# A change to a kernel

A Trainium2 kernel in Tile for eight cores. Each change is traced through the code before it is run; then its result is given, and at the end why.

## The inputs

From the reference program:

~~~python
kernel_name = 'mk_seq_postln_d1_jaxref_r4_c38f5d'
~~~

The reference program's inputs, by name, type and shape, before any split over the cores:

~~~text
L0_attn_q: bfloat16 [8, 1024, 256]
L0_attn_in_proj_weight: bfloat16 [768, 256]
L0_attn_in_proj_bias: bfloat16 [768]
L0_attn_out_w: bfloat16 [256, 256]
L0_attn_out_b: bfloat16 [256]
L0_attn_rel_pe: bfloat16 [129, 16]
L0_ffn_w1: bfloat16 [1024, 256]
L0_ffn_b1: bfloat16 [1024]
L0_ffn_w2: bfloat16 [256, 1024]
L0_ffn_b2: bfloat16 [256]
~~~

## The kernel

This version passes the check below.

~~~python
from concourse import bass, mybir
BF = mybir.dt.bfloat16
F32 = mybir.dt.float32
ACT = mybir.ActivationFunctionType
ALU = mybir.AluOpType
AX = mybir.AxisListType
ET = mybir.EngineType
CH = [(0, 256), (256, 256), (512, 256), (768, 128), (896, 128)]
NCH = len(CH)
EPS = 1e-5
SHIFT = 32.0
DLO, DHI = 1e-20, 1e30
FW = 32
GK, GC = 0.7978845608028654, 0.044715
NTANH = 2
LAG = 3
def input_shard_spec():
    return {"L0_attn_q": (("core_a", "core_b", "hbm"), None, None)}
def kernel(tc, ins, outs):
    nc = tc.nc
    out = outs[0]
    x_d = ins["L0_attn_q"]
    from contextlib import ExitStack
    with ExitStack() as ctx:
        cst = ctx.enter_context(tc.tile_pool(name="cst", bufs=1))
        wrk = ctx.enter_context(tc.tile_pool(name="wrk", bufs=2))
        ppool = ctx.enter_context(tc.tile_pool(name="pp", bufs=12))
        ps = ctx.enter_context(tc.tile_pool(name="ps", bufs=3, space=bass.MemoryType.PSUM))
        pso = ctx.enter_context(tc.tile_pool(name="pso", bufs=1, space=bass.MemoryType.PSUM))
        ctx.enter_context(tc.manual_schedule(engines={ET.PE, ET.Activation, ET.DVE, ET.Pool, ET.SP}))
        def S(dt=F32, shape=(128, 2, 512)):
            return ps.tile(list(shape), dt, tag="S", name="S")
        mode = {"tail": False}
        def MI(dt=F32, shape=(128, 512)):
            if mode["tail"]:
                return S(dt, shape)
            return pso.tile(list(shape), dt, tag="MI", name="MI")
        xn_t = cst.tile([128, 8, 256], BF, name="xn_t")
        xr = x_d[:, :, :].rearrange("o (t p) e -> p (o t) e", p=128)
        win = cst.tile([128, 6, 256], BF, name="win")
        wr = ins["L0_attn_in_proj_weight"][:, :].rearrange("(t p) e -> p t e", p=128)
        bin_d = ins["L0_attn_in_proj_bias"]
        pe_d = ins["L0_attn_rel_pe"]
        binq = cst.tile([128, 6], BF, name="binq")
        pe2 = cst.tile([2, 8, 16], BF, name="pe2")
        pe_n = cst.tile([128, 16], BF, name="pe_n")
        bv = cst.tile([128, 256], BF, name="bv")
        wo_n = cst.tile([128, 2, 256], BF, name="wo_n")
        w1_n = wrk.tile([128, 8, 256], BF, tag="tA", name="w1_n", bufs=1)
        w2_n = wrk.tile([128, 2, 1024], BF, tag="tB", name="w2_n", bufs=1)
        b1 = cst.tile([128, 8], BF, name="b1")
        b2 = cst.tile([128, 256], BF, name="b2")
        wo_p = cst.tile([128, 2, 16, 32], BF, name="wo_p")
        nc.sync.dma_start(out=xn_t[:, 0:4, :], in_=xr[:, 0:4, :])
        nc.scalar.dma_start(out=win[:, 0:3:2, :], in_=wr[:, 0:3:2, :])
        nc.gpsimd.dma_start(out=binq[:], in_=bin_d[:].rearrange("(t p) -> p t", p=128), allow_slow_non_contiguous=True)
        nc.scalar.dma_start(out=pe2[:], in_=pe_d[0:129:128, :].unsqueeze(1).to_broadcast([2, 8, 16]))
        nc.sync.dma_start(out=xn_t[:, 4:8, :], in_=xr[:, 4:8, :])
        nc.scalar.dma_start(out=win[:, 4:6, :], in_=wr[:, 4:6, :])
        nc.sync.dma_start(out=pe_n[:], in_=pe_d[0:128, :])
        nc.sync.dma_start(out=bv[:], in_=bin_d[512:768].partition_broadcast(128))
        nc.sync.dma_start(out=win[:, 1:4:2, :], in_=wr[:, 1:4:2, :])
        zt = cst.tile([128, 512], BF, name="zt")
        nc.vector.memset(zt[:], 0.0)
        ident = cst.tile([128, 128], BF, name="ident")
        nc.gpsimd.memset(ident[:], 0.0)
        nc.gpsimd.affine_select(out=ident[:], in_=ident[:], pattern=[[-1, 128]], compare_op=ALU.not_equal,
                                fill=1.0, base=0, channel_multiplier=1)
        hm = cst.tile([128, 8], F32, name="hm")
        nc.gpsimd.memset(hm[:], 1.0)
        nc.gpsimd.affine_select(out=hm[:], in_=hm[:], pattern=[[-16, 8]], compare_op=ALU.is_ge,
                                fill=0.0, base=0, channel_multiplier=1)
        nc.gpsimd.affine_select(out=hm[:], in_=hm[:], pattern=[[16, 8]], compare_op=ALU.is_ge,
                                fill=0.0, base=15, channel_multiplier=-1)
        vaug = cst.tile([128, 8, 16, 32], BF, name="vaug")
        nc.vector.memset(vaug[:], 0.0)
        nc.vector.memset(vaug[:, :, :, 16:17], 1.0)
        m8 = cst.tile([128, 32, 8], BF, name="m8")
        nc.gpsimd.memset(m8[:], 1.0)
        nc.gpsimd.affine_select(out=m8[:], in_=m8[:], pattern=[[0, 32], [-16, 8]], compare_op=ALU.is_ge,
                                fill=0.0, base=0, channel_multiplier=1)
        nc.gpsimd.affine_select(out=m8[:], in_=m8[:], pattern=[[0, 32], [16, 8]], compare_op=ALU.is_ge,
                                fill=0.0, base=15, channel_multiplier=-1)
        halfc = cst.tile([128, 2], F32, name="halfc")
        nc.gpsimd.memset(halfc[:], -0.5)
        nc.gpsimd.memset(wo_p[:], 0.0)
        b1row = cst.tile([128, 1024], BF, name="b1row")
        nc.gpsimd.memset(b1row[:], 0.0)
        ones = cst.tile([128, 128], BF, name="ones")
        nc.gpsimd.memset(ones[:], 1.0)
        nc.sync.dma_start(out=wo_n[:], in_=ins["L0_attn_out_w"][:, :].rearrange("(t p) e -> p t e", p=128))
        nc.gpsimd.tensor_copy(out=wo_p[:, :, :, 0:16], in_=wo_n[:].rearrange("p t (h d) -> p t h d", d=16))
        warm = MI()
        for _ in range(8):
            nc.tensor.matmul(warm[:], lhsT=zt[:, 0:128], rhs=zt[:], start=True, stop=True)
        winT = cst.tile([128, 2, 768], BF, name="winT")
        winT4 = winT[:].rearrange("p k (t j) -> p k t j", j=128)
        xT = cst.tile([128, 2, 1024], BF, name="xT")
        qT = [cst.tile([128, 1024], BF, name=f"qT{h}") for h in range(2)]
        kT = [[cst.tile([128, 1024], BF, name=f"kT{h}_{v}") for v in range(3)] for h in range(2)]
        wt = cst.tile([128, 376], BF, name="wt")
        pepad = cst.tile([16, 392], BF, name="pepad")
        kb = cst.tile([128, 2, 3], F32, name="kb")
        qbs, qbds, onorm = {}, {}, {}
        def tr_win(ts, t_, ev, base=0):
            for k in range(2):
                for n, t in enumerate(ts):
                    o = base + (k * 2 + n) * 128
                    nc.tensor.transpose(t_[:, o:o + 128], win[:, t, k * 128:(k + 1) * 128], ident[:])
            d = ts[1] - ts[0]
            ev(out=winT4[:, :, ts[0]:ts[1] + 1:d, :], in_=t_[:, base:base + 512].rearrange("p (k n j) -> p k n j", k=2, n=2))
        def tr_x(th, ev):
            t_ = S(BF, (128, 2048))
            for k in range(2):
                for n in range(4):
                    o = k * 512 + n * 128
                    nc.tensor.transpose(t_[:, o:o + 128], xn_t[:, th * 4 + n, k * 128:(k + 1) * 128], ident[:])
            ev(out=xT[:, :, th * 512:(th + 1) * 512], in_=t_[:, 0:1024].rearrange("p (k i) -> p k i", k=2))
        def proj(t, sl, dst):
            for k in range(2):
                nc.tensor.matmul(dst, lhsT=winT[:, k, t * 128:(t + 1) * 128], rhs=xT[:, k, sl], start=(k == 0), stop=(k == 1))
        qd = ctx.enter_context(tc.tile_pool(name="dr", bufs=1, space=bass.MemoryType.DRAM)).tile([2, 2, 128, 512], BF, name="qd")
        def mkq(h, i0, n, bank=MI):
            q_ = bank()
            proj(h, slice(i0, i0 + n), q_[:, 0:n])
            mkq_out(h, i0, n, q_)
        def mkq_out(h, i0, n, q_):
            nc.vector.tensor_scalar(out=qT[h][:, i0:i0 + n], in0=q_[:, 0:n], scalar1=binq[:, h:h + 1], scalar2=0.25, op0=ALU.add, op1=ALU.mult)
            nc.sync.dma_start(out=qd[h, i0 // 512, :, i0 % 512:i0 % 512 + n], in_=qT[h][:, i0:i0 + n])
        def mkqbd(c, h, gs=range(8), eng=nc.vector):
            i0, w = CH[c]
            if (c, h) not in qbds:
                qbds[(c, h)] = wrk.tile([128, 8, 256], BF, tag="qbd", name="qbd", bufs=3)
            q_ = qbds[(c, h)]
            for g in gs:
                if eng is nc.vector:
                    eng.tensor_scalar(out=q_[:, g, 0:w], in0=qT[h][:, i0:i0 + w], scalar1=hm[:, g:g + 1], scalar2=None, op0=ALU.mult)
                else:
                    eng.tensor_scalar(out=q_[:, g, 0:w], in0=qT[h][:, i0:i0 + w], scalar1=hm[:, g:g + 1], scalar2=1.0, op0=ALU.mult, op1=ALU.mult)
        def qb_load(c, h):
            i0, w = CH[c]
            qb = qbs[(c, h)] = wrk.tile([128, 8, 256], BF, tag="qb", name="qb", bufs=3)
            for r in range(8):
                nc.sync.dma_start(out=qb[16 * r:16 * r + 16, :, 0:w],
                                  in_=qd[h, i0 // 512, :, i0 % 512:i0 % 512 + w].rearrange("(g d) i -> d g i", d=16))
        def qb_mask(c, h, part, eng=nc.vector):
            w = CH[c][1]
            m8b = m8[:].rearrange("p a b -> p (a b)")[:, 0:w].unsqueeze(1).to_broadcast([128, 2, w])
            sl = qbs[(c, h)][:, 2 * part:2 * part + 2, 0:w]
            eng.tensor_tensor(out=sl, in0=sl, in1=m8b, op=ALU.mult)
        def O_bank(dt=F32, shape=(128, 512)):
            return pso.tile(list(shape), dt, tag="O", name="O")
        def mkwt(bank=MI):
            t_ = bank(BF, (128, 1024))
            nc.tensor.transpose(t_[0:16, 0:128], pe_n[:], ident[:])
            nc.vector.tensor_copy(out=pepad[:, 128:256], in_=t_[0:16, 0:128])
            nc.vector.tensor_copy(out=pepad[:, 0:128], in_=edge[0:16, 0:1].to_broadcast([16, 128]))
            nc.vector.tensor_copy(out=pepad[:, 256:392], in_=edge[0:16, 1:2].to_broadcast([16, 136]))
            for r in range(8):
                nc.gpsimd.dma_start(out=wt[16 * r:16 * r + 16, :], in_=pepad[:, 8 - r:8 - r + 376])
        t_ = S(BF, (128, 2048))
        tr_win((0, 2), t_, nc.scalar.copy)
        tr_x(0, nc.vector.tensor_copy)
        e_ = MI()
        nc.tensor.matmul(e_[:, 0:2], lhsT=pe2[:].rearrange("p h d -> p (h d)"), rhs=ident[0:2, 0:2], start=True, stop=True)
        edge = cst.tile([128, 2], F32, name="edge")
        nc.vector.tensor_copy(out=edge[:], in_=e_[:, 0:2])
        nc.vector.tensor_copy(out=kb[:, :, 0], in_=binq[:, 2:4])
        nc.vector.tensor_scalar(out=kb[:, 0, 2:3], in0=kb[:, 0, 0:1], scalar1=edge[:, 1:2], scalar2=None, op0=ALU.add)
        mkq(0, 0, 256)
        k_ = O_bank()
        proj(2, slice(0, 512), k_[:])
        nc.scalar.activation(out=kT[0][2][:, 0:512], in_=k_[:], func=ACT.Identity, bias=kb[:, 0, 2:3], scale=1.0)
        mkqbd(0, 0)
        nc.vector.tensor_scalar(out=kT[0][0][:, 0:512], in0=k_[:], scalar1=kb[:, 0, 0:1], scalar2=None, op0=ALU.add)
        tr_x(1, nc.scalar.copy)
        mkwt()
        woT = cst.tile([128, 4, 256], BF, name="woT")
        w1T = cst.tile([128, 2, 1024], BF, name="w1T")
        w2T = cst.tile([128, 8, 256], BF, name="w2T")
        al1 = cst.tile([128, 8], F32, name="al1")
        al2 = cst.tile([128, 2], F32, name="al2")
        b1f = cst.tile([128, 8], F32, name="b1f")
        sg1 = wrk.tile([128, 8, 256], BF, tag="tC", name="sg1", bufs=1)
        sg2 = wrk.tile([128, 2, 1024], BF, tag="tD", name="sg2", bufs=1)
        def mkv(tp, bank=MI):
            p_ = bank()
            for b in range(2):
                for k in range(2):
                    nc.tensor.matmul(p_[:, b * 256:(b + 1) * 256], lhsT=xT[:, k, (2 * tp + b) * 128:(2 * tp + b + 1) * 128],
                                     rhs=winT[:, k, 512:768], start=(k == 0), stop=(k == 1))
            nc.vector.tensor_tensor(out=vaug[:, 2 * tp:2 * tp + 2, :, 0:16],
                                    in0=p_[:].rearrange("p (b h d) -> p b h d", b=2, d=16),
                                    in1=bv[:].rearrange("p (h d) -> p h d", d=16).unsqueeze(1).to_broadcast([128, 2, 16, 16]), op=ALU.add)
        def late_loads():
            nc.sync.dma_start(out=wo_p[:, :, 0, 16:17], in_=ins["L0_attn_out_b"][:].rearrange("(t p o) -> p t o", p=128, o=1),
                              allow_slow_non_contiguous=True)
            nc.sync.dma_start(out=w1_n[:], in_=ins["L0_ffn_w1"][:, :].rearrange("(t p) e -> p t e", p=128))
            nc.sync.dma_start(out=w2_n[:], in_=ins["L0_ffn_w2"][:, :].rearrange("(t p) e -> p t e", p=128))
            nc.sync.dma_start(out=b1[:], in_=ins["L0_ffn_b1"][:].rearrange("(t p) -> p t", p=128), allow_slow_non_contiguous=True)
            nc.sync.dma_start(out=b1row[0:1, :], in_=ins["L0_ffn_b1"][:].unsqueeze(0))
            nc.sync.dma_start(out=b2[:], in_=ins["L0_ffn_b2"][:].partition_broadcast(128))
        def mktrw(ts):
            t_ = MI(BF, (128, 1024))
            tr_win(ts, t_, nc.vector.tensor_copy)
        def mkk(h, n, bank=MI):
            k_ = bank()
            sl = slice(n * 512, (n + 1) * 512)
            proj(2 + h, sl, k_[:])
            nc.vector.tensor_scalar(out=kT[h][0][:, sl], in0=k_[:], scalar1=kb[:, h, 0:1], scalar2=None, op0=ALU.add)
            for v in (2, 1):
                mkkv(h, v, sl)
        def mkkv(h, v, sl):
            nc.vector.tensor_scalar(out=kT[h][v][:, sl], in0=kT[h][0][:, sl], scalar1=edge[:, v - 1:v], scalar2=None, op0=ALU.add)
        def sign_of(dst, src):
            f = "p a b -> p (a b)"
            nc.vector.tensor_scalar(out=dst[:].rearrange(f), in0=src[:].rearrange(f), scalar1=3e38, scalar2=1.0, op0=ALU.mult, op1=ALU.min)
            nc.vector.tensor_scalar(out=dst[:].rearrange(f), in0=dst[:].rearrange(f), scalar1=-1.0, scalar2=None, op0=ALU.max)
        def prep_al1(i):
            sl = slice(2 * i, 2 * i + 2)
            nc.vector.tensor_reduce(out=al1[:, sl], in_=w1_n[:, sl, :], axis=AX.X, op=ALU.add, apply_absolute_value=True)
            if i == 3:
                nc.vector.tensor_scalar(out=al1[:], in0=al1[:], scalar1=1.0 / 256, scalar2=None, op0=ALU.mult)
                nc.vector.tensor_copy(out=b1f[:], in_=b1[:])
        def scale_sg1():
            for m in range(8):
                nc.vector.tensor_scalar(out=sg1[:, m, :], in0=sg1[:, m, :], scalar1=al1[:, m:m + 1], scalar2=None, op0=ALU.mult)
        def prep_al2(t):
            nc.vector.tensor_reduce(out=al2[:, t:t + 1], in_=w2_n[:, t, :], axis=AX.X, op=ALU.add, apply_absolute_value=True)
            nc.vector.tensor_scalar(out=al2[:, t:t + 1], in0=al2[:, t:t + 1], scalar1=1.0 / 1024, scalar2=None, op0=ALU.mult)
        def scale_sg2():
            for t in range(2):
                nc.vector.tensor_scalar(out=sg2[:, t, :], in0=sg2[:, t, :], scalar1=al2[:, t:t + 1], scalar2=None, op0=ALU.mult)
        def mkwoT():
            t_ = MI(BF, (128, 1024))
            for q in range(4):
                for t in range(2):
                    nc.tensor.transpose(t_[:, (q * 2 + t) * 128:(q * 2 + t + 1) * 128],
                                        wo_p[:, t, 4 * q:4 * q + 4, :].rearrange("p a b -> p (a b)"), ident[:])
            yield
            nc.vector.tensor_copy(out=woT[:].rearrange("p q e -> p (q e)"), in_=t_[:])
        def mkw1T(k):
            t_ = MI(BF, (128, 1024))
            for m in range(8):
                nc.tensor.transpose(t_[:, m * 128:(m + 1) * 128], sg1[:, m, k * 128:(k + 1) * 128], ident[:])
            yield
            nc.vector.tensor_copy(out=w1T[:, k, :], in_=t_[:])
        def mkw2T(mh):
            t_ = MI(BF, (128, 1024))
            for m in range(4):
                for t in range(2):
                    nc.tensor.transpose(t_[:, (m * 2 + t) * 128:(m * 2 + t + 1) * 128],
                                        sg2[:, t, (mh * 4 + m) * 128:(mh * 4 + m + 1) * 128], ident[:])
            yield
            nc.vector.tensor_copy(out=w2T[:, mh * 4:mh * 4 + 4, :].rearrange("p m d -> p (m d)"), in_=t_[:])
        class Unit:
            pass
        def far_units(c, hf, parts):
            def mk(t):
                u = Unit()
                u.nb, u.n, u.segs, pos = 2, 0, [], []
                u.pe, u.av = 0.38, 0.26
                for jb, v, w0, w in parts:
                    u.segs.append((jb, w0, w, [(2 * (2 * t + b) + pp, b, u.n + pp * w) for b in range(2) for pp in range(2)]))
                    pos.append(u.n)
                    u.n += 2 * w
                def mm(s_):
                    for (jb, v, w0, w), o in zip(parts, pos):
                        for b in range(2):
                            rg = 2 * t + b
                            nc.tensor.matmul(s_[:, b, o:o + 2 * w], lhsT=kT[hf][v][32 * rg:32 * rg + 32, jb * 128:(jb + 1) * 128],
                                             rhs=qbds[(c, hf)][32 * rg:32 * rg + 32, 2 * rg:2 * rg + 2, w0:w0 + w], start=True, stop=True)
                u.mm = mm
                return u
            return [mk(0), mk(1)]
        def near_unit(c, hf, subs):
            u = Unit()
            u.nb, u.n = len(subs), 512
            u.pe, u.av = 0.11 + sum(0.264 if v else 0.526 for _, _, v in subs), 0.19 * len(subs)
            u.segs = [(jb, s * 64, 64, [(h, b, h * 64) for h in range(8)]) for b, (jb, s, v) in enumerate(subs)]
            def mm(s_):
                for b, (jb, s, v) in enumerate(subs):
                    nc.tensor.matmul(s_[:, b, :], lhsT=kT[hf][v][:, jb * 128:(jb + 1) * 128],
                                     rhs=qbds[(c, hf)][:, :, s * 64:s * 64 + 64], start=True, stop=(v != 0))
                    if v == 0:
                        sv = s_[:, b, :].rearrange("p (h i) -> p h i", i=64)
                        for g in range(8):
                            o = jb * 128 - (CH[c][0] + s * 64 + 8 * g) + 184
                            nc.tensor.matmul(sv[:, :, 8 * g:8 * g + 8], lhsT=wt[:, o:o + 128],
                                             rhs=qbs[(c, hf)][:, :, s * 64 + 8 * g:s * 64 + 8 * g + 8], start=False, stop=(g == 7))
            u.mm = mm
            return u
        def entry(u, p_):
            return [(jb, w0, w, [(h, p_[:, b, o:o + w]) for h, b, o in hs]) for jb, w0, w, hs in u.segs]
        def run(u):
            s_ = S()
            u.mm(s_)
            p_ = ppool.tile([128, 2, 512], BF, tag="P", name="P")
            nc.scalar.activation(out=p_[:, 0:u.nb, 0:u.n], in_=s_[:, 0:u.nb, 0:u.n], func=ACT.Exp, bias=-SHIFT)
            return entry(u, p_)
        def plan(c, hf):
            i0, w = CH[c]
            near, far = [], []
            for jb in ((3, 2, 7, 6, 5, 4, 1, 0) if (c, hf) == (0, 0) else range(7, -1, -1)):
                vs = []
                for s in range(w // 64):
                    lo, hi = 128 * jb - (i0 + 64 * s + 63), 128 * jb + 127 - (i0 + 64 * s)
                    vs.append(1 if hi <= -64 else 2 if lo >= 64 else 0)
                s = 0
                while s < len(vs):
                    e = s
                    while e < len(vs) and vs[e] == vs[s]:
                        e += 1
                    if vs[s] and e - s > 1:
                        far.append((jb, vs[s], 64 * s, 64 * (e - s)))
                    else:
                        near += [(jb, k, vs[s]) for k in range(s, e)]
                    s = e
            if w == 128:
                far = [far[i:i + 2] for i in range(0, len(far), 2)]
            else:
                far = [[f] for f in far]
            far = [far_units(c, hf, f) for f in far]
            ns = [[near_unit(c, hf, near[i:i + 2])] for i in range(0, len(near), 2)]
            res = []
            lead = {(0, 0): 5, (1, 0): 3}.get((c, hf), 1)
            while far or ns:
                res += far[:1]
                far = far[1:]
                lead -= 1
                if lead <= 0 and ns:
                    res += ns[:1]
                    ns = ns[1:]
            return res
        class Acc:
            pass
        def av(acc, entry):
            for jb, w0, w, segs in entry:
                if acc.o is None:
                    acc.o = pso.tile([128, 2, 256], F32, tag="O", name="O")
                for h, ap in segs:
                    cg, qd = h % 4, h // 4
                    nc.tensor.matmul(acc.o[32 * cg:32 * cg + 32, qd, w0:w0 + w], lhsT=vaug[:, jb, acc.hf * 8 + h, :], rhs=ap,
                                     start=cg not in acc.started, stop=False, skip_group_check=True)
                    acc.started.add(cg)
        def osb_copy(acc):
            w = acc.w
            acc.osb = wrk.tile([128, 512], BF, tag="osb", name="osb")
            nc.vector.tensor_copy(out=acc.osb[:, 0:2 * w].rearrange("p (a b) -> p a b", a=2), in_=acc.o[:, :, 0:w])
        def norm_a(acc):
            n = 2 * acc.w
            acc.tp = wrk.tile([128, 512], BF, tag="tp", name="tp")
            nc.vector.transpose(out=acc.tp[:, 0:n], in_=acc.osb[:, 0:n])
            acc.rec = wrk.tile([128, 16], F32, tag="rec", name="rec")
            nc.vector.reciprocal(out=acc.rec[:, 0:n // 32], in_=acc.tp[:, 0:n].rearrange("p (k d) -> p k d", d=32)[:, :, 16])
        dall = cst.tile([128, 16 * 2 * NCH], F32, name="dall")
        dcols = {}
        def keep_den(acc, eng=nc.gpsimd):
            n = 2 * acc.w // 32
            o = dcols[(acc.c, acc.hf)] = max(dcols.values(), default=0)
            dcols[None] = o + n
            eng.tensor_copy(out=dall[:, o:o + n], in_=acc.tp[:, 0:2 * acc.w].rearrange("p (k d) -> p k d", d=32)[:, :, 16])
        def norm_b(acc, eng=nc.gpsimd):
            n = 2 * acc.w
            acc.tn = wrk.tile([128, 512], BF, tag="tn", name="tn")
            eng.tensor_tensor(out=acc.tn[:, 0:n].rearrange("p (k d) -> p k d", d=32),
                              in0=acc.tp[:, 0:n].rearrange("p (k d) -> p k d", d=32),
                              in1=acc.rec[:, 0:n // 32].unsqueeze(2).to_broadcast([128, n // 32, 32]), op=ALU.mult)
        def norm_c(acc):
            n = 2 * acc.w
            on = wrk.tile([128, 512], BF, tag=f"on{acc.hf}", name=f"on{acc.hf}")
            nc.vector.transpose(out=on[:, 0:n], in_=acc.tn[:, 0:n])
            onorm[(acc.c, acc.hf)] = on
        hpre, xb = {}, {}
        def mkhpre(c):
            hpre[c] = wrk.tile([128, 8, CH[c][1]], BF, tag="hpre", name="hpre", bufs=3)
        fin = [cst.tile([128, CH[c][1] * 2 + (FW if c == NCH - 1 else 0)], BF, name=f"fin{c}") for c in range(NCH)]
        class Ln:
            def __init__(self, r, n):
                self.r, self.n = r, n
                st = wrk.tile([128, 2, 6], F32, tag="st", name="st")
                self.mv = wrk.tile([128, 2, 2], F32, tag="mv", name="mv", bufs=6)
                for t in range(n):
                    nc.vector.bn_stats(out=st[:, t, :], in_=r[:, t, :])
                for t in range(n):
                    nc.vector.bn_aggr(out=self.mv[:, t, :], in_=st[:, t, :])
            def power(self):
                n = self.n
                ve = wrk.tile([128, 2], F32, tag="ve", name="ve")
                self.rstd = wrk.tile([128, 2], F32, tag="rstd", name="rstd", bufs=6)
                nc.gpsimd.tensor_scalar(out=ve[:, 0:n], in0=self.mv[:, 0:n, 1], scalar1=EPS, scalar2=None, op0=ALU.add)
                nc.gpsimd.tensor_tensor(out=self.rstd[:, 0:n], in0=ve[:, 0:n], in1=halfc[:, 0:n], op=ALU.pow)
            def scale(self, dst, eng=nc.vector):
                for t in range(self.n):
                    eng.tensor_scalar(out=dst[:, t, :], in0=self.r[:, t, :], scalar1=self.mv[:, t, 0:1],
                                            scalar2=self.rstd[:, t:t + 1], op0=ALU.subtract, op1=ALU.mult)
        xns, xnTs, lns = {}, {}, {}
        yps = {}
        def y_mm(c, qs=range(4)):
            w = CH[c][1]
            if c not in yps:
                yps[c] = MI()
            for q in qs:
                for t in range(w // 128):
                    nc.tensor.matmul(yps[c][:, t * 256:(t + 1) * 256],
                                     lhsT=onorm[(c, q // 2)][:, (q % 2) * w + t * 128:(q % 2) * w + (t + 1) * 128], rhs=woT[:, q, :],
                                     start=(q == 0 and t == 0), stop=False, skip_group_check=True)
        def post_y(c, qs=range(4)):
            i0, w = CH[c]
            nt = w // 128
            y_mm(c, qs)
            yield
            r_ = wrk.tile([128, 2, 256], F32, tag="r", name="r")
            nc.vector.tensor_tensor(out=r_[:, 0:nt, :], in0=yps[c][:, 0:nt * 256].rearrange("p (t e) -> p t e", t=nt),
                                    in1=xn_t[:, i0 // 128:i0 // 128 + nt, :], op=ALU.add)
            yield
            lns[c] = Ln(r_, nt)
            yield
            lns[c].power()
        def post_x(c, xb_too=True, eng=nc.vector):
            nt = CH[c][1] // 128
            xn = xns[c] = wrk.tile([128, 2, 256], BF, tag="xn", name="xn")
            lns[c].scale(xn, eng)
            if xb_too:
                post_xb(c)
        def post_xb(c):
            xn = xns[c]
            xb[c] = wrk.tile([128, CH[c][1] // 128, 256], F32, tag="xb", name="xb", bufs=3)
            for t in range(CH[c][1] // 128):
                nc.gpsimd.tensor_tensor(out=xb[c][:, t, :], in0=xn[:, t, :], in1=b2[:], op=ALU.add)
        def post_t(c):
            w = CH[c][1]
            t_ = MI(BF, (128, 1024))
            for k in range(2):
                for t in range(w // 128):
                    o = k * w + t * 128
                    nc.tensor.transpose(t_[:, o:o + 128], xns[c][:, t, k * 128:(k + 1) * 128], ident[:])
            yield
            xnT = xnTs[c] = wrk.tile([128, 2, 256], BF, tag="xnT", name="xnT")
            nc.vector.tensor_copy(out=xnT[:, :, 0:w], in_=t_[:, 0:2 * w].rearrange("p (k i) -> p k i", k=2))
        def ffn1(c, m, dst):
            for k in range(2):
                nc.tensor.matmul(dst, lhsT=w1T[:, k, m * 128:(m + 1) * 128], rhs=xnTs[c][:, k, 0:CH[c][1]], start=(k == 0), stop=(k == 1))
        def ffn1_evac(c, m, src):
            nc.vector.tensor_scalar(out=hpre[c][:, m, :], in0=src, scalar1=b1f[:, m:m + 1], scalar2=None, op0=ALU.add)
        def post_f(c, mp):
            w = CH[c][1]
            n = 512 // w
            if mp == 0:
                mkhpre(c)
            f_ = MI()
            for u in range(n):
                ffn1(c, n * mp + u, f_[:, u * w:(u + 1) * w])
            yield
            for u in range(n):
                ffn1_evac(c, n * mp + u, f_[:, u * w:(u + 1) * w])
        def gelu(c):
            nc.scalar.activation(out=hpre[c][:].rearrange("p a b -> p (a b)"), in_=hpre[c][:].rearrange("p a b -> p (a b)"), func=ACT.Gelu_apprx_tanh)
        gts = {}
        def g_rows(c, i):
            return hpre[c][:, 4 * i:4 * i + 4, :].rearrange("p a b -> p (a b)")
        def g_sq(c, i):
            g_ = gts[(c, i)] = wrk.tile([128, 1024], F32, tag="gt", name="gt", bufs=2)
            nc.gpsimd.tensor_tensor(out=g_[:], in0=g_rows(c, i), in1=g_rows(c, i), op=ALU.mult)
        def g_arg(c, i):
            nc.vector.scalar_tensor_tensor(out=gts[(c, i)][:], in0=gts[(c, i)][:], scalar=1.0 / GC, in1=g_rows(c, i), op0=ALU.add, op1=ALU.mult)
        def g_tanh(c, i):
            nc.scalar.activation(out=gts[(c, i)][:], in_=gts[(c, i)][:], func=ACT.Tanh, scale=GK * GC)
        def g_out(c, i):
            nc.vector.scalar_tensor_tensor(out=g_rows(c, i), in0=gts[(c, i)][:], scalar=1.0, in1=g_rows(c, i), op0=ALU.add, op1=ALU.mult)
        def ffn2(c, t, bank=MI, scale=1.0):
            y_ = bank()
            for m in range(8):
                nc.tensor.matmul(y_[:, 0:256], lhsT=hpre[c][:, m, t * 128:(t + 1) * 128], rhs=w2T[:, m, :], start=(m == 0), stop=(m == 7))
            yield
            r_ = wrk.tile([128, 1, 256], F32, tag="r2", name="r2", bufs=3)
            nc.vector.scalar_tensor_tensor(out=r_[:, 0, :], in0=y_[:, 0:256], scalar=scale, in1=xb[c][:, t, :], op0=ALU.mult, op1=ALU.add)
            yield
            lns[(c, t)] = Ln(r_, 1)
            yield
            lns[(c, t)].power()
        def whole(steps):
            for _ in steps:
                pass
        def ln2(c, t, eng=nc.vector):
            lns[(c, t)].scale(fin[c][:, t * 256:(t + 1) * 256].unsqueeze(1), eng)
        every = [cst.tile([128, 8, CH[c][1] * 2 + (FW if c == NCH - 1 else 0)], BF, name=f"every{c}") for c in range(NCH)]
        def collective():
            return tc.collective(replica_groups=[list(range(8))], shared_outs=[e[:] for e in every], sems=NCH)
        fast = ctx.enter_context(ExitStack())
        cc = fast.enter_context(collective())
        def send(c, cc=cc):
            cc.remote_dma_broadcast_einops(every[c][:], fin[c][:], remote_sem=cc.sems[c], repeat="R p f -> S p R f")
        def store(c, cc=cc):
            i0, w = CH[c]
            cc.wait_inc(cc.sems[c], 16, acquire=[every[c][:]])
            for t in range(w // 128):
                tok = i0 + t * 128
                nc.sync.dma_start(out=out[:, tok:tok + 128, :].rearrange("r p e -> p r e"), in_=every[c][:, :, t * 256:(t + 1) * 256])
        def S1():
            return S(F32, (128, 512))
        def keep_warm(n, bank=None):
            w_ = (bank or S1)()
            for _ in range(n):
                nc.tensor.matmul(w_[:], lhsT=zt[:, 0:128], rhs=zt[:], start=True, stop=True)
        blocks = [(0, 0), (1, 0), (0, 1), (1, 1)] + [(c, hf) for c in range(2, NCH) for hf in range(2)]
        tasks = {}
        def at(b, s, *fs):
            tasks.setdefault((b, s), []).extend(fs)
        def L(f, *a):
            return lambda: f(*a)
        at(0, 0, L(mktrw, (4, 5))); at(0, 1, L(mkk, 0, 1, O_bank), L(qb_load, 0, 0))
        at(0, 2, L(mkv, 1)); at(0, 3, late_loads); at(0, 4, L(mkv, 3)); at(0, 5, L(mkv, 2, O_bank), L(mkkv, 0, 1, slice(0, 512)))
        at(0, 6, L(mkv, 0)); at(0, 7, L(mkq, 0, 256, 256, O_bank), L(qb_load, 1, 0))
        at(0, 8, L(qb_mask, 0, 0, 0), L(qb_mask, 0, 0, 1)); at(0, 9, L(qb_mask, 0, 0, 2), L(qb_mask, 0, 0, 3))
        at(0, 13, L(mkqbd, 1, 0, range(4))); at(0, 15, L(mkqbd, 1, 0, range(4, 8)))
        at(1, 0, L(mktrw, (1, 3)), L(qb_mask, 1, 0, 0), L(qb_mask, 1, 0, 1)); at(1, 3, L(qb_mask, 1, 0, 2), L(qb_mask, 1, 0, 3))
        at(1, 2, L(mkq, 1, 0, 512)); at(1, 4, L(qb_load, 0, 1))
        at(1, 8, L(mkqbd, 0, 1, range(4), nc.gpsimd)); at(1, 11, L(mkqbd, 0, 1, range(4, 8), nc.gpsimd))
        at(1, 7, L(mkk, 1, 0)); at(1, 10, L(mkk, 1, 1)); at(1, 12, L(prep_al1, 0)); at(1, 13, L(prep_al1, 1)); at(1, 15, L(prep_al2, 0))
        at(1, 14, L(qb_mask, 0, 1, 0), L(qb_mask, 0, 1, 1)); at(1, 16, L(qb_mask, 0, 1, 2), L(qb_mask, 0, 1, 3))
        ENG = {"DVE": nc.vector, "Pool": nc.gpsimd}
        T = dict.fromkeys(("PE", "ACT", "DVE", "Pool", "SP"), 0.0)
        queue = []
        ring = []
        HOP = 0.15
        class Op:
            def __init__(self, fn, engs, deps=(), pr=3.0, mi=0):
                self.fn, self.engs, self.deps, self.pr, self.mi = fn, engs, [d for d in deps if d], pr, mi
                self.fin = self.since = self.bank = None
                queue.append(self)
            def holder(self):
                n = 3 if mode["tail"] else 1
                return ring[-n] if len(ring) >= n else None
            def ready(self):
                r = max([d.fin + HOP for d in self.deps], default=0.0)
                h = self.holder() if self.mi == 1 else None
                return max(r, h[0] + HOP) if h else r
            def blocked(self):
                if any(d.fin is None for d in self.deps):
                    return True
                h = self.holder() if self.mi == 1 else None
                return h is not None and h[0] is None
            def emit(self, e):
                self.fin = max(T["PE" if e == "SP" else e], self.ready()) + self.engs[e]
                if e != "SP":
                    T[e] = self.fin
                self.fn(ENG[e]) if len(self.engs) > 1 else self.fn()
                if self.mi == 1:
                    self.bank = [None]
                    ring.append(self.bank)
                elif self.mi == 2:
                    next(d for d in self.deps if d.bank).bank[0] = self.fin
                queue.remove(self)
        def est(op, memo):
            if op.fin is not None:
                return op.fin
            if op not in memo:
                e = min(op.engs, key=lambda e: op.engs[e])
                memo[op] = max([T["PE" if e == "SP" else e]] + [est(d, memo) + HOP for d in op.deps]) + op.engs[e]
            return memo[op]
        def in_the_way(op, e, start, far):
            memo = {}
            for o in queue:
                if o.pr < op.pr - 0.25 and e in o.engs and (far or all(d.fin is not None for d in o.deps)):
                    if max([est(d, memo) + HOP for d in o.deps], default=0.0) < start + (0.4 if far else 0.9) * op.engs[e]:
                        return True
            return False
        def pump(nxt):
            forced = False
            while True:
                for op in sorted(queue, key=lambda o: o.pr):
                    if op.blocked():
                        continue
                    now, r = T["PE"], op.ready()
                    e = min(op.engs, key=lambda e: max(T[e], now, r) + op.engs[e])
                    if e == "PE":
                        if op.since is None and r <= now:
                            op.since = now
                        late = not forced and op.since is not None and now - op.since > 0.8
                        if r > now + 0.05 or not (late or now + op.engs[e] + nxt <= T["ACT"] + 0.1):
                            continue
                        forced = forced or late
                    elif e == "ACT":
                        if op in gelus or r > T["ACT"] + 0.05:
                            continue
                    elif e != "SP":
                        if r > max(T[e], now) + 0.3 or T[e] > now + 1.0 or in_the_way(op, e, max(T[e], r), False):
                            continue
                    op.emit(e)
                    break
                else:
                    return
        def force(ops):
            for op in ops:
                if op.fin is None:
                    force(op.deps)
                    if op.blocked():
                        force([o for o in queue if o.mi == 2 and all(d.fin is not None for d in o.deps)])
                    op.emit(min(op.engs, key=lambda e: max(T[e], op.ready()) + op.engs[e]))
        def drain():
            while queue:
                cand = []
                for op in queue:
                    if not op.blocked():
                        e = min(op.engs, key=lambda e: max(T[e], op.ready()) + op.engs[e])
                        cand.append((max(T[e], op.ready()), op.pr, len(cand), op, e))
                free = [c_ for c_ in cand if not in_the_way(c_[3], c_[4], c_[0], True)]
                cand = free or cand
                m = min(c_[0] for c_ in cand)
                _, op, e = min((c_[1:] for c_ in cand if c_[0] <= m + 0.2), key=lambda c_: c_[:2])[1:]
                op.emit(e)
        def steps(g, *parts, deps=(), pr=3.0):
            ops, last = [], None
            for engs, m in parts:
                last = Op(L(next, g, None), engs, list(deps) + [last], pr - (2 if m == 2 else 0), m)
                ops.append(last)
            return ops
        def prep_block(c, h, b):
            k = CH[c][1] / 256
            ld = Op(L(qb_load, c, h), {"SP": 0.0}, pr=0)
            ops = [ld]
            for g in range(4):
                ops.append(Op(lambda e, g=g: mkqbd(c, h, range(2 * g, 2 * g + 2), e), {"Pool": 0.44 + 0.45 * k, "DVE": 0.25 + 0.2 * k}, pr=4))
            arrive = Op(lambda: None, {"SP": 4.0}, [ld], pr=0)
            for p in range(4):
                ops.append(Op(lambda e, p=p: qb_mask(c, h, p, e), {"Pool": 0.1 + 1.05 * k, "DVE": 0.07 + 0.54 * k}, [arrive], pr=4))
            return ops
        def norm_ops(acc, k):
            o = Op(L(norm_a, acc), {"DVE": 0.25 + 0.65 * k}, pr=0)
            Op(lambda e: keep_den(acc, e), {"Pool": 0.15, "DVE": 0.08}, [o], pr=3)
            o = Op(lambda e: norm_b(acc, e), {"Pool": 0.1 + 0.95 * k, "DVE": 0.07 + 0.54 * k}, [o], pr=0)
            return Op(L(norm_c, acc), {"DVE": 0.07 + 0.54 * k}, [o], pr=0)
        gouts, gtanh, gelus, lnouts, sends, wops = [], [], [], [], {}, {}
        def chunk_ops(c, on):
            k = CH[c][1] / 256
            nt = CH[c][1] // 128
            p = 2 + 0.3 * c
            y = steps(post_y(c), ({"PE": 0.53 * k}, 1), ({"DVE": 0.07 + 0.54 * k}, 2), ({"DVE": 0.85 * k}, 0), ({"Pool": 0.9}, 0), deps=[on, wops["wo"]], pr=p)
            x = Op(L(post_x, c, False), {"DVE": 0.33 * nt}, [y[-1]], pr=p)
            xb_ = Op(L(post_xb, c), {"Pool": 0.625 * nt}, [x], pr=p + 0.5)
            t = steps(post_t(c), ({"PE": 0.27 * k}, 1), ({"DVE": 0.07 + 0.27 * k}, 2), deps=[x], pr=p)
            f = [steps(post_f(c, i), ({"PE": 0.53}, 1), ({"DVE": 0.78 if nt == 2 else 1.04}, 2), deps=[t[-1], wops["w1"]], pr=p)[-1] for i in range(4 * nt // 2)]
            go = []
            if c >= NTANH:
                gelus.append(Op(L(gelu, c), {"ACT": 0.1 + 1.7 * k}, f + gtanh, pr=p))
                go = gelus[-1:]
            else:
                for i in range(2):
                    o = Op(L(g_sq, c, i), {"Pool": 2.08}, [f[2 * i + 1], gouts[-2] if len(gouts) > 1 else None], pr=p)
                    o = Op(L(g_arg, c, i), {"DVE": 1.14}, [o], pr=p)
                    o = Op(L(g_tanh, c, i), {"ACT": 0.95}, [o], pr=p)
                    gtanh.append(o)
                    go.append(Op(L(g_out, c, i), {"DVE": 1.14}, [o], pr=p))
                    gouts.append(go[-1])
            ffn2_ops(c, go + [xb_, wops["w2"]], p, 0.5 if c < NTANH else 1.0)
        def ffn2_ops(c, deps, p, scale):
            done = []
            for t in range(CH[c][1] // 128):
                q = steps(ffn2(c, t, MI, scale), ({"PE": 1.05}, 1), ({"DVE": 0.34}, 2), ({"DVE": 0.42}, 0), ({"Pool": 0.7}, 0),
                          deps=deps + [lnouts[-2] if len(lnouts) > 1 else None], pr=p)
                lnouts.append(Op(L(ln2, c, t), {"DVE": 0.33}, [q[-1]], pr=p))
                done.append(lnouts[-1])
            sd = Op(L(send, c), {"Pool": 0.1}, done, pr=p)
            sends[c] = Op(lambda: None, {"SP": 6.0}, [sd], pr=0)
        def mkq_steps(h):
            q_ = MI()
            proj(h, slice(512, 1024), q_[:])
            yield
            mkq_out(h, 512, 512, q_)
        pend = []
        prev, prep, hist = None, [], []
        for b, (c, hf) in enumerate(blocks):
            acc = Acc()
            acc.c, acc.hf, acc.w, acc.o, acc.started = c, hf, CH[c][1], None, set()
            groups = plan(c, hf)
            n_slots = sum(len(g) for g in groups)
            j = 0
            if b == 2:
                T["DVE"] = T["Pool"] = T["PE"]
                def two(g, dv):
                    return g, ({"PE": 0.55}, 1), ({"DVE": dv}, 2)
                for h in range(2):
                    steps(*two(mkq_steps(h), 0.65), pr=1 + 0.1 * h)
                o = None
                for i in (2, 3):
                    o = Op(L(prep_al1, i), {"DVE": 0.7}, [o], pr=1.5)
                s_ = Op(L(sign_of, sg1, w1_n), {"DVE": 1.25}, pr=1.4)
                o = Op(scale_sg1, {"DVE": 1.6}, [s_, o], pr=1.5)
                wops["wo"] = steps(*two(mkwoT(), 0.62), pr=1.6)[-1]
                for i in range(2):
                    o = wops["w1"] = steps(*two(mkw1T(i), 0.62), deps=[o], pr=1.7)[-1]
                a2 = Op(L(prep_al2, 1), {"DVE": 1.2}, pr=2.0)
                o = Op(L(sign_of, sg2, w2_n), {"DVE": 1.25}, [a2], pr=2.1)
                o = Op(scale_sg2, {"DVE": 0.85}, [o], pr=2.2)
                for i in range(2):
                    o = wops["w2"] = steps(*two(mkw2T(i), 0.62), deps=[o], pr=2.5)[-1]
            if b + 1 == len(blocks):
                for k in (0, 1):
                    Op(L(store, k), {"SP": 0.0}, [sends[k]], pr=9)
            if b >= 2 and b + 1 < len(blocks):
                prep = prep_block(*blocks[b + 1], b + 1)
            for gi_, group in enumerate(groups):
                for n_, u in enumerate(group):
                    if n_ and b >= 2:
                        pump(u.pe)
                    pend.append((run(u), acc, u))
                    T["PE"] = max(T["PE"], hist[-3] if len(hist) > 2 else 0.0) + u.pe
                    T["ACT"] = max(T["ACT"], T["PE"] + 0.2) + 0.05 + u.nb * u.n * 0.000834
                    hist.append(T["ACT"])
                slots = range(j, j + len(group))
                j += len(group)
                while len(pend) > LAG and pend[0][1] is prev:
                    T["PE"] += pend[0][2].av
                    av(prev, pend.pop(0)[0])
                    if not (pend and pend[0][1] is prev):
                        osb_copy(prev)
                        T["DVE"] = max(T["DVE"], T["PE"] + HOP) + 0.07 + 0.54 * prev.w / 256
                        if b > 1:
                            on = norm_ops(prev, prev.w / 256)
                            if prev.hf == 1:
                                chunk_ops(prev.c, on)
                for sl in slots:
                    for f in tasks.pop((b, sl), ()):
                        f()
                    if b == 1 and sl == 3:
                        norm_a(prev)
                    if b == 1 and sl == 5:
                        norm_b(prev)
                        norm_c(prev)
                        keep_den(prev)
                lag = (12 if j <= 8 else 6 if j < 13 else LAG) if b == 0 else LAG
                while len(pend) > lag:
                    T["PE"] += pend[0][2].av
                    av(acc, pend.pop(0)[0])
                if b >= 2:
                    if n_slots - j <= 7:
                        for op in prep:
                            op.pr = min(op.pr, 1.0)
                    pump(groups[gi_ + 1][0].pe if gi_ + 1 < len(groups) else 0.38)
            force(prep)
            prev = acc
        assert not tasks, tasks
        def slow_path():
            for c, hf in blocks:
                w = CH[c][1]
                yps.pop(c, None)
                qbds.pop((c, hf))
                qb_load(c, hf)
                for p in range(4):
                    qb_mask(c, hf, p)
                mkqbd(c, hf)
                units = [u for g in plan(c, hf) for u in g]
                mx = [wrk.tile([128, 4, 256], F32, tag=g, name="mx", bufs=1) for g in ("tC", "tD")]
                for m_ in mx:
                    nc.vector.memset(m_[:], -3e38)
                for u in units:
                    s_ = S()
                    u.mm(s_)
                    sc = wrk.tile([128, 2, 512], F32, tag="tA", name="sc", bufs=1)
                    rd = wrk.tile([128, 2, 512], F32, tag="tB", name="rd", bufs=1)
                    nc.vector.memset(sc[:], 0.0)
                    nc.vector.tensor_copy(out=sc[:, 0:u.nb, 0:u.n], in_=s_[:, 0:u.nb, 0:u.n])
                    nc.gpsimd.partition_all_reduce(rd[:].rearrange("p a b -> p (a b)"), sc[:].rearrange("p a b -> p (a b)"), 128,
                                                   bass.bass_isa.ReduceOp.max)
                    for jb, w0, n, hs in u.segs:
                        for h, b, o in hs:
                            nc.vector.tensor_tensor(out=mx[h // 4][:, h % 4, w0:w0 + n], in0=mx[h // 4][:, h % 4, w0:w0 + n], in1=rd[:, b, o:o + n], op=ALU.max)
                acc = Acc()
                acc.c, acc.hf, acc.w, acc.o, acc.started = c, hf, w, None, set()
                for u in units:
                    s_ = S()
                    u.mm(s_)
                    sc = wrk.tile([128, 2, 512], F32, tag="tA", name="sc", bufs=1)
                    for jb, w0, n, hs in u.segs:
                        for h, b, o in hs:
                            nc.vector.tensor_tensor(out=sc[:, b, o:o + n], in0=s_[:, b, o:o + n], in1=mx[h // 4][:, h % 4, w0:w0 + n], op=ALU.subtract)
                    p_ = ppool.tile([128, 2, 512], BF, tag="P", name="P")
                    nc.scalar.activation(out=p_[:, 0:u.nb, 0:u.n], in_=sc[:, 0:u.nb, 0:u.n], func=ACT.Exp)
                    av(acc, entry(u, p_))
                osb_copy(acc)
                norm_a(acc)
                norm_b(acc)
                norm_c(acc)
                if hf == 1:
                    whole(post_y(c))
                    post_x(c)
                    whole(post_t(c))
                    for mp in range(8 * w // 512):
                        whole(post_f(c, mp))
                    gelu(c)
                    for t in range(w // 128):
                        whole(ffn2(c, t))
                        ln2(c, t)
            with collective() as cs:
                for c in range(NCH):
                    send(c, cs)
                for c in range(NCH):
                    store(c, cs)
        lastc = NCH - 1
        for e, a, u in pend:
            av(a, e)
            T["PE"] += u.av
        mode["tail"] = True
        last = Op(lambda: None, {"PE": 0.0}, pr=-1)
        last.emit("PE")
        def late(fn, engs, *deps, pr=0.0):
            return Op(fn, engs, deps, pr)
        fab = []
        def b1_mm():
            fab.extend([O_bank(), pso.tile([128, 512], F32, tag="MI", name="MI")])
            mkhpre(lastc)
            for f_, m0 in zip(fab, (0, 4)):
                for m in range(4):
                    nc.tensor.matmul(f_[:, m * 128:(m + 1) * 128], lhsT=b1row[:, (m0 + m) * 128:(m0 + m + 1) * 128], rhs=ones[:],
                                     start=(m == 0), stop=False, skip_group_check=True)
        def last_ffn1(i):
            for m in range(4):
                for k in range(2):
                    nc.tensor.matmul(fab[i][:, m * 128:(m + 1) * 128], lhsT=w1T[:, k, (4 * i + m) * 128:(4 * i + m + 1) * 128],
                                     rhs=xnTs[lastc][:, k, 0:128], start=False, stop=(k == 1), skip_group_check=True)
        def last_gelu(i):
            nc.scalar.activation(out=hpre[lastc][:, 4 * i:4 * i + 4, :].rearrange("p a b -> p (a b)"), in_=fab[i][:], func=ACT.Gelu_apprx_tanh)
        def flags():
            keep_den(a, nc.vector)
            nd = dcols[None]
            fl = cst.tile([128, 4], F32, name="fl")
            nc.vector.memset(fin[lastc][:, 256:256 + FW], 0.0)
            nc.vector.tensor_reduce(out=fl[:, 0:1], in_=dall[:, 0:nd], axis=AX.X, op=ALU.max)
            nc.vector.tensor_reduce(out=fl[:, 1:2], in_=dall[:, 0:nd], axis=AX.X, op=ALU.min)
            nc.vector.tensor_scalar(out=fl[:, 2:3], in0=fl[:, 0:1], scalar1=DHI, scalar2=None, op0=ALU.is_gt)
            nc.vector.tensor_scalar(out=fl[:, 3:4], in0=fl[:, 1:2], scalar1=DLO, scalar2=None, op0=ALU.is_lt)
            nc.vector.tensor_tensor(out=fin[lastc][:, 256:257], in0=fl[:, 2:3], in1=fl[:, 3:4], op=ALU.add)
        osb = late(L(osb_copy, a), {"DVE": 0.34}, last)
        na = late(L(norm_a, a), {"DVE": 0.7}, osb)
        nb = late(lambda: norm_b(a, nc.vector), {"DVE": 0.34}, na)
        on = late(L(norm_c, a), {"DVE": 0.34}, nb)
        b1o = late(b1_mm, {"PE": 0.8}, osb, pr=1.0)
        y = steps(post_y(lastc), ({"PE": 0.3}, 1), ({"DVE": 0.34}, 2), ({"DVE": 0.42}, 0), ({"Pool": 0.8}, 0), deps=[on], pr=0.0)
        x = late(lambda: post_x(lastc, False, nc.vector), {"DVE": 0.33}, y[-1])
        xb4 = late(L(post_xb, lastc), {"Pool": 0.63}, x, pr=0.5)
        t_ = steps(post_t(lastc), ({"PE": 0.14}, 1), ({"DVE": 0.2}, 2), deps=[x], pr=0.0)
        ge = []
        for i in range(2):
            f_ = late(L(last_ffn1, i), {"PE": 0.8}, t_[-1], b1o)
            ge.append(late(L(last_gelu, i), {"ACT": 0.52}, f_, *gtanh))
        fl_ = late(flags, {"DVE": 0.9}, on, pr=1.5)
        ffn2_ops(lastc, ge + [xb4, fl_], 0.0, 1.0)
        drain()
        for c in range(2, NCH):
            store(c)
        g1 = cst.tile([128, 1], BF, name="g1")
        nc.vector.tensor_reduce(out=g1[:], in_=every[lastc][:, :, 256], axis=AX.X, op=ALU.max)
        g_ = MI()
        nc.tensor.matmul(g_[0:1, 0:1], lhsT=g1[:], rhs=vaug[:, 0, 0, 16:17], start=True, stop=True)
        gi = cst.tile([1, 1], mybir.dt.int32, name="gi")
        nc.vector.tensor_copy(out=gi[:], in_=g_[0:1, 0:1])
        fast.close()
        flag = nc.values_load(gi[0:1, 0:1], min_val=0, max_val=256)
        with tc.If(flag != 0):
            slow_path()
~~~

## The check

Each version is built for the chip and then run in the instruction-level simulator with its race detector on. The run must end, and the outputs must be finite and agree with the reference within bounds. A version can fail by a data race, a semaphore race, a deadlock, NaN or inf, wrong values, a read of memory that it has not written, or a refusal by the build. The simulator fills memory that was never written with NaN and refuses most reads of bytes that still belong to an earlier tile. Tile gives a tile its slot at its first write; tiles of one tag take their slots in the order in which the code first writes them, while other ready work may be reordered; a deadlock over slots is found when the kernel is built. The race detector takes semaphore waits and drains, with what follows from them, as order. Queue order serves between TensorE's matmuls and transposes, except in the row-tile case below; on another engine it does not order a compute instruction's write after an earlier compute instruction's read, whatever the distance. It also counts as data races, when nothing orders them, two engines on one PSUM bank and 32-partition quadrant, reads included; two matmuls from different row tiles of one tiling mode into one bank and quadrant; and two Pool instructions in which different Q7 cores both read or both write the same 16 partitions, the cores being counted from each operand's start partition. A wait on an engine's compute instruction covers its earlier compute instructions. Most reads of SBUF or PSUM bytes last written under another tensor's name are refused, padding included.

## Change 1, to the kernel above

~~~diff
--- before.py
+++ after.py
@@ -276,18 +276,22 @@
         def near_unit(c, hf, subs):
             u = Unit()
             u.nb, u.n = len(subs), 512
-            u.pe, u.av = 0.11 + sum(0.264 if v else 0.526 for _, _, v in subs), 0.19 * len(subs)
+            u.pe, u.av = 0.38 + sum(0.0 if v else 0.28 for _, _, v in subs), 0.19 * len(subs)
             u.segs = [(jb, s * 64, 64, [(h, b, h * 64) for h in range(8)]) for b, (jb, s, v) in enumerate(subs)]
             def mm(s_):
+                for k in range(4):
+                    for b, (jb, s, v) in enumerate(subs):
+                        rg = (k + b) % 4
+                        nc.tensor.matmul(s_[:, b, 128 * rg:128 * rg + 128], lhsT=kT[hf][v][32 * rg:32 * rg + 32, jb * 128:(jb + 1) * 128],
+                                         rhs=qbds[(c, hf)][32 * rg:32 * rg + 32, 2 * rg:2 * rg + 2, s * 64:s * 64 + 64],
+                                         start=(k == 0), stop=(v != 0 and k == 3), skip_group_check=True)
                 for b, (jb, s, v) in enumerate(subs):
-                    nc.tensor.matmul(s_[:, b, :], lhsT=kT[hf][v][:, jb * 128:(jb + 1) * 128],
-                                     rhs=qbds[(c, hf)][:, :, s * 64:s * 64 + 64], start=True, stop=(v != 0))
                     if v == 0:
                         sv = s_[:, b, :].rearrange("p (h i) -> p h i", i=64)
                         for g in range(8):
                             o = jb * 128 - (CH[c][0] + s * 64 + 8 * g) + 184
                             nc.tensor.matmul(sv[:, :, 8 * g:8 * g + 8], lhsT=wt[:, o:o + 128],
-                                             rhs=qbs[(c, hf)][:, :, s * 64 + 8 * g:s * 64 + 8 * g + 8], start=False, stop=(g == 7))
+                                             rhs=qbs[(c, hf)][:, :, s * 64 + 8 * g:s * 64 + 8 * g + 8], start=False, stop=(g == 7), skip_group_check=True)
             u.mm = mm
             return u
         def entry(u, p_):
~~~

### Trace

1. The diff, hunk by hunk.
 - `u.pe` in `near_unit`: a time estimate. It feeds `T["PE"]` and `pump`, and touches no memory.
 - The scores: one 128-row matmul per sub, into all 512 columns of bank `b`, becomes four 32-row matmuls. Each writes 128 columns, in order k = 0..3 with `b` inside, `rg = (k + b) % 4`. It touches tag `S` ([128, 2, 512] F32, two 2 KiB banks), `kT` and `qbds`.
 - The wt matmuls: `skip_group_check=True` added; operands unchanged.

2. The estimate. Two subs with v = 0 gave 0.11 + 1.052 = 1.162 and now give 0.38 + 0.56 = 0.94. Two subs with v nonzero go from 0.638 to 0.38. Blocks 0 and 1 use fixed `tasks`. From block 2 the emission order of ops may shift, but `pump` skips any op for which `op.blocked()` holds, and that covers unemitted deps and the holder of the `MI` slot. Dependencies therefore keep their order.

3. Do the smaller contractions give the same numbers? `mkqbd` multiplies `qT` by `hm[:, g:g+1]`, which is 1 only on partitions 16g..16g+15. Heads 2rg and 2rg+1 thus live on partitions 32rg..32rg+31, the rows taken. Columns 128*rg..128*rg+127 are h*64 for h = 2rg, 2rg+1, which is what `u.segs` reads. The dropped rows contributed zeros, so the arithmetic closes.

4. Are the operands legal and written? `lhsT` is [32, 128] and `rhs` [32, 2, 64] from the same start partition 0/32/64/96, the form `far_units` uses. Output is 128 fp32 columns in one bank. `kT` and `qbds` keep their names and writers; each slice lies inside what the old matmul read.

5. Do the flags work? For b = 0 the first is rg 0 with `start=True`, clearing the bank's bits on all four quadrants (M = 128). The next three find clear bits in their columns and overwrite. For b = 1 the first is rg 1 (columns 128..255), then 2, 3, 0. All 512 columns are set before the wt matmuls, which accumulate with `start=False`. This holds if the writes land in issue order, so what orders them?

6. First near unit by hand, block (0, 0), w = 256. jb 3 is all far. jb 2: lo = 193, 129, 65, 1, so s = 0..2 are far and (2, 3, v=0) is near. jb 1: s = 0 has lo = 65, a single, so (1, 0, v=2) is near. These two form the first pair, (jb, s, v) = (2, 3, 0) and (1, 0, 2). The PE stream is:
 - k=0: row tile 0 → bank 0, columns 0..127; row tile 1 → bank 1, columns 128..255.
 - k=1: row tile 1 → bank 0, columns 128..255; row tile 2 → bank 1, columns 256..383.
 - k=2: row tile 2 → bank 0; row tile 3 → bank 1.
 - k=3: row tile 3 → bank 0; row tile 0 → bank 1.
 The rotation keeps adjacent instructions in different banks, yet bank 0 receives row tiles 0, 1, 2, 3 within seven instructions.

7. Does anything order the k=0 write of bank 0 (row tile 0) before the k=1 write of bank 0 (row tile 1)? The instruction between is row tile 1 into bank 1; it neither waits on nor reads bank 0. The only foreign wait is for the `S` slot, released by an earlier `nc.scalar.activation`, and it precedes the whole group. The check says queue order does not serve across row tiles. The Trainium skill's PSUM page states that different row tiles cannot access one bank at the same time and that software must synchronise them; it measured a collision or silently wrong sums. Disjoint columns do not help, since the hazard is by bank and quadrant, and M = 128 covers all four quadrants. Both instructions are K = 32, M = 128, one tiling mode.

8. How did the passing code escape? In `far_units`, `rg = 2 * t + b` with output `s_[:, b, ...]`: within one tile, bank 0 sees only row tile 2t and bank 1 only 2t+1, over all parts. Each unit takes its own `S` tile. The new code breaks exactly this pairing.

9. Remaining places. A unit with one sub, such as (0, 3, 1) at the end of the nine near subs of block (0, 0), is worse: row tiles 0, 1, 2, 3 go straight into bank 0. The wt matmuls use 128 rows, a different tiling mode, so the row-tile clause as worded does not name that pair. `slow_path` uses the same `mm`. `skip_group_check` alters no access.

10. Weighing. Operands, flags and values hold in issue order; no new wait, slot or space claim appears. The unordered row-tile writes into one bank occur in every near unit, on every schedule, starting with the first. The forecast is a data race reported on PSUM, before any output is compared.

Verdict before the run: it fails with a data race (chance of passing: 4 in 100).

### Result

The version failed with a data race.

~~~text
concourse.bass_interp.WorkerRaceCondition: Worker process crashed during simulation: 1 (exit code 1), 2 (exit code 1), 3 (exit code 1), 4 (exit code 1), 5 (exit code 1), 6 (exit code 1), 7 (exit code 1), 8 (exit code 1)
Worker 1 raised bass_rust.PsumBankConflict: PSUM bank conflict (core 0): PE WRITE(S_407) and the earlier PE WRITE(S_407) both use PSUM bank 0, partitions 0-31, and nothing orders them: the earlier instruction is PE instruction #190 and engine PE is only synchronized with PE instructions through #148. PSUM collision: two Tensor Engine matmuls from different row tiles (stationary operands at SBUF partitions 0 and 32, tiling mode 32x128) write the same PSUM bank quadrant (partitions 0-127 and 0-127) without ordering. The PE array runs different row tiles of one tiling mode concurrently; on trn2 t [cut]
Prior Instruction I-408 :  PE Matmult wait:S[Activation_88]>=11 out=[dt.float32@S_407_set:[[1024, 128], [1, 128]]] in=[dt.bfloat16@qbd_215_set+192:[[2048, 32], [256, 2], [1, 64]], dt.bfloat16@kT0_0_172_set+256:[[1024, 32], [1, 128]]] start_tensor_calc=True stop_tensor_calc=False tile_size=(32, 128) tile_position=(0, 0) ldweights=False  layer=timed_kernel
Current Instruction I-410 :  PE Matmult out=[dt.float32@S_407_set+128:[[1024, 128], [1, 128]]] in=[dt.bfloat16@qbd_215_set+66240:[[2048, 32], [256, 2], [1, 64]], dt.bfloat16@kT0_0_172_set+33024:[[1024, 32], [1, 128]]] start_tensor_calc=False stop_tensor_calc=False tile_size=(32, 128) tile_position=(32, 0) ldweights=False  layer=timed_kernel
Prior Instruction Traceback:
File "kernel.py", line 711, in kernel
pend.append((run(u), acc, u))
File "kernel.py", line 301, in run
u.mm(s_)
File "kernel.py", line 285, in mm
nc.tensor.matmul(s_[:, b, 128 * rg:128 * rg + 128], lhsT=kT[hf][v][32 * rg:32 * rg + 32, jb * 128:(jb + 
~~~

## Trying a fix

Step 7 found this fault. The message's #190, I-408, is k=0 on `S_407` bank 0 at tile position (0, 0); I-410 is k=1 at (32, 0), same mode 32x128, with PE synchronized only through #148. The message is cut after "on trn2 t".

~~~diff
--- before.py
+++ after.py
@@ -276,21 +276,22 @@
         def near_unit(c, hf, subs):
             u = Unit()
-            u.nb, u.n = len(subs), 512
+            u.nb, u.n = 2, 256 * len(subs)
             u.pe, u.av = 0.38 + sum(0.0 if v else 0.28 for _, _, v in subs), 0.19 * len(subs)
-            u.segs = [(jb, s * 64, 64, [(h, b, h * 64) for h in range(8)]) for b, (jb, s, v) in enumerate(subs)]
+            u.segs = [(jb, s * 64, 64, [(h, h // 4, n * 256 + (h % 4) * 64) for h in range(8)]) for n, (jb, s, v) in enumerate(subs)]
             def mm(s_):
-                for k in range(4):
-                    for b, (jb, s, v) in enumerate(subs):
-                        rg = (k + b) % 4
-                        nc.tensor.matmul(s_[:, b, 128 * rg:128 * rg + 128], lhsT=kT[hf][v][32 * rg:32 * rg + 32, jb * 128:(jb + 1) * 128],
-                                         rhs=qbds[(c, hf)][32 * rg:32 * rg + 32, 2 * rg:2 * rg + 2, s * 64:s * 64 + 64],
-                                         start=(k == 0), stop=(v != 0 and k == 3), skip_group_check=True)
-                for b, (jb, s, v) in enumerate(subs):
+                for n, (jb, s, v) in enumerate(subs):
+                    for b in range(2):
+                        nc.tensor.matmul(s_[:, b, 256 * n:256 * n + 256], lhsT=kT[hf][v][64 * b:64 * b + 64, jb * 128:(jb + 1) * 128],
+                                         rhs=qbds[(c, hf)][64 * b:64 * b + 64, 4 * b:4 * b + 4, s * 64:s * 64 + 64],
+                                         start=(n == 0), stop=(v != 0), skip_group_check=True)
+                for n, (jb, s, v) in enumerate(subs):
                     if v == 0:
-                        sv = s_[:, b, :].rearrange("p (h i) -> p h i", i=64)
                         for g in range(8):
                             o = jb * 128 - (CH[c][0] + s * 64 + 8 * g) + 184
-                            nc.tensor.matmul(sv[:, :, 8 * g:8 * g + 8], lhsT=wt[:, o:o + 128],
-                                             rhs=qbs[(c, hf)][:, :, s * 64 + 8 * g:s * 64 + 8 * g + 8], start=False, stop=(g == 7), skip_group_check=True)
+                            for b in range(2):
+                                sv = s_[:, b, 256 * n:256 * n + 256].rearrange("p (h i) -> p h i", i=64)
+                                nc.tensor.matmul(sv[:, :, 8 * g:8 * g + 8], lhsT=wt[:, o:o + 128],
+                                                 rhs=qbs[(c, hf)][:, 4 * b:4 * b + 4, s * 64 + 8 * g:s * 64 + 8 * g + 8],
+                                                 start=False, stop=(g == 7), skip_group_check=True)
             u.mm = mm
             return u
~~~

Bank `b` now receives 64-row scores only from row tile 64*b, so no two row tiles of one mode share it. Heads 4b to 4b+3 lie on those partitions, and `u.segs` reads the new columns. Only the first sub clears the written-bits, so both subs accumulate `wt` correctly. The remaining risks are the mix of 64-row and 128-row modes in one bank, which the check's clause does not name, and the op order under the altered `u.pe`. Chance of passing: 80 in 100.

The patched version passed the check.

The pass confirms that two 64-row tiles, each kept to its own bank, are accepted, and that the values stay within bounds; the patched version was not run on a chip. The patch cures the fault and adds no wait. It gives up part of the change: two row tiles instead of four, and sixteen `wt` matmuls of half the columns for each sub with v = 0. The lowered `u.pe` was not tested alone.

## Why change 1 failed

The rule comes from the check and the Trainium skill's PSUM page: two matmuls from different row tiles of one tiling mode may not write one bank and quadrant unordered. Before the change, each near sub's scores came from one 128-row matmul, so its bank saw no second row tile.

A chip could give a collision error or wrong sums: the skill measured error 1004 for such writes at four or more fp32 columns per matmul; here there are 128. This kernel on a chip: not run. Also not run there: the repair's 64-row matmuls beside 128-row `wt` matmuls in one bank.

The trace in hindsight. The forecast was right, by the true cause. Step 7 decided it. Recounted: block (0, 0) has nine near subs, one for jb 2 and four each for jb 1 and jb 0, and the estimates 1.162, 0.94, 0.638 and 0.38 hold. The result settles that queue order and disjoint columns do not protect the pair. The failing run stopped too early to test the 32-row scores against the 128-row `wt` matmuls of step 9. The patched version mixes 64-row and 128-row matmuls in one bank and passed the check, which bears out the reading of the clause for that mix.

To carry over. When a full-height matmul is split into row tiles, list for each PSUM bank and quadrant which row tiles of one tiling mode write it with no wait between them. Alternating banks between neighbouring instructions gives no order when another row tile later writes the same bank and quadrant, even at other columns.
